# A change to a kernel

A Trainium2 kernel in raw Bass. Each change is traced through the code before it is run; then its result is given, and at the end why.

## The inputs

From the reference program:

~~~python
kernel_name = 'mk_metaformer_d2_conv_nchw128_r2_4f5443'
~~~

The reference program's inputs, by name, type and shape:

~~~text
x: float32 [16, 64, 36, 100]
L0_conv_w_d: float32 [64, 64, 1, 9]
L0_conv_w_u: float32 [64, 64, 1, 9]
L0_conv_w_r: float32 [64, 64, 9, 1]
L0_conv_w_l: float32 [64, 64, 9, 1]
L0_ffn_gate_w: float32 [32, 64]
L0_ffn_gate_b: float32 [32]
L0_ffn_weight1: float32 [32, 65, 256]
L0_ffn_weight2: float32 [32, 257, 64]
L1_conv_w_d: float32 [64, 64, 1, 9]
L1_conv_w_u: float32 [64, 64, 1, 9]
L1_conv_w_r: float32 [64, 64, 9, 1]
L1_conv_w_l: float32 [64, 64, 9, 1]
L1_ffn_W: float32 [64, 64]
L1_ffn_V: float32 [64, 64]
L1_ffn_gamma: float32 [64]
L1_ffn_beta: float32 [64]
~~~

## The kernel

This version passes the check below. Parts that the changes do not touch are left out, as marked.

~~~python
import concourse.bass as bass
from concourse import mybir
from contextlib import ExitStack
B, C, H, W = 16, 64, 36, 100
HB = B // 2
S = H * W
HP, WP = H // 2, W // 2
SLOT = S // 2
HALF = (HB + 1) * SLOT
KT = 9
OFFS = (0, -2, -1, 1, 2)
NO = len(OFFS)
CH_ROWS = 4
CH = CH_ROWS * W
NCH = H // CH_ROWS
UNIT = 2 * CH
RING = 3
SQUARES = 8
TOKEN_SQUARES = 6
LANDED = 2 * 16
E, D1, HID, D2, TOPK = 32, C + 1, 256, 257, 8
NG = 4
TC = 120
NTC = S // TC
XT_BLOCKS = 4
XT_BATCHES = 2 * NTC // XT_BLOCKS
EDGE = 1
SPLIT_TAPS = 2 * 2 * NO * 128
SPLIT_LINES = 4 * HB * (WP + 2 * EDGE)
LEFT = SPLIT_TAPS + SPLIT_LINES
SEG = 30
BODY = 4
FILL_T = 5
FILLS = SEG // FILL_T
EPS_C, EPS_T, EPS_BN = 1e-6, 1e-5, 1e-5
GONE = -3e38
def metaformer(nc, x, conv_w, gate_w, gate_b, weight1, weight2, rnn_w, rnn_v, gamma, beta, out, t_dram, x1_dram, x2_dram):
    fp32, fp32r = mybir.dt.float32, mybir.dt.float32r
    ALU = mybir.AluOpType
    ACT = mybir.ActivationFunctionType
    ds = bass.ds
    with ExitStack() as ctx:
        def sb(name, shape):
            return ctx.enter_context(nc.sbuf_tensor(name, shape, fp32))
        def sem(name):
            return ctx.enter_context(nc.semaphore(name))
        img = sb("img", [128, 2 * HALF])
        with nc.sbuf_tensor("split", [128, SPLIT_TAPS + SPLIT_LINES], fp32r) as split:
            pass
        xl = sb("xl", [128, 2 * NTC * 128])
        ring = sb("ring", [128, RING * UNIT])
        sums = sb("sums", [128, RING * UNIT])
# ... lines 53 to 55 left out
        spread32 = sb("spread32", [128, 5 * 128])
        row_squares = [xl[:, j * CH:(j + 1) * CH] for j in range(SQUARES)]
        token_squares = [taps[:, j * CH:(j + 1) * CH] for j in range(TOKEN_SQUARES)]
        tt = sb("tt", [TC, 2 * XT_BLOCKS * 128])
# ... lines 60 to 72 left out
        graw = sb("graw", [E, C])
        vt = sb("vt", [65, 64])
        wraw_r = sb("wraw_r", [64, 128])
        wbd = sb("wbd", [128, 128])
        gb = sb("gb", [64, 2])
        bnm = sb("bnm", [128, 16])
        fold = sb("fold", [128, 128])
        warm = sb("warm", [1, 1])
        idle = ctx.enter_context(nc.sbuf_tensor("idle", [128, 512], mybir.dt.bfloat16))
        eps = sb("eps", [128, 5])
        ones = sb("ones", [1, B])
        PS = [ctx.enter_context(nc.psum_tensor(f"ps{i}", [128, 512], fp32)) for i in range(8)]
        def half(buf, h):
            return buf[h * 64:(h + 1) * 64]
        wraw = xl[:, 0:2 * C * KT]
        wt = xl[0:64, 2 * C * KT:2 * C * KT + 2 * KT * 128].rearrange("p (a k s o) -> p a k s o", a=2, k=KT, s=2)
        hidden = xl[:, S + 1024:S + 2048]
        outt = xl[0:64, S + 2048:S + 2560]
        yb = xl[0:65, 0:2 * SEG * B].rearrange("p (s t b) -> p s b t", s=2, b=B)
        x2b = xl[0:64, 1920:3840].rearrange("p (b t) -> p b t", b=B)
        ob = xl[0:64, 3840:5760].rearrange("p (b t) -> p b t", b=B)
        wsc = [xl[:, 5760 + h * 64:5824 + h * 64] for h in range(2)]
        wrow = xl[0:64, 5888:5952]
        stage = [xl[:, 5952 + j * SEG * HB:5952 + (j + 1) * SEG * HB].rearrange("p (t b) -> p t b", b=HB) for j in range(2)]
        swap = [xl[0:64, LEFT + h * HB * WP:LEFT + (h + 1) * HB * WP].rearrange("p (b j) -> p b j", b=HB) for h in range(2)]
        column = [xl[:, LEFT + (2 * WP + h * HP) * HB:LEFT + (2 * WP + (h + 1) * HP) * HB].rearrange("p (b j) -> p b j", b=HB) for h in range(2)]
        taps_part = [split[:, p * 2 * NO * 128:(p + 1) * 2 * NO * 128] for p in range(2)]
        def split_line(h, part):
            n = HB * (WP + 2 * EDGE)
            a = SPLIT_TAPS + (2 * h + part) * n
            return split[:, a:a + n].rearrange("p (b j) -> p b j", b=HB)
        def line_pairs(h, part, a=0, b=WP):
            return split_line(h, part)[:, :, EDGE + a:EDGE + b]
        slots = img[:, :].rearrange("p (z b t) -> p z b t", z=2, b=HB + 1)
        def w1_at(e):
            if e < 28:
                return slots[0:D1, 0, 1 + 2 * (e // 7), (e % 7) * HID:(e % 7 + 1) * HID]
            b, a = (3, e - 28) if e < 31 else (5, 0)
            return slots[0:D1, 1, b, 16 * C + a * HID:16 * C + (a + 1) * HID]
        def w2_at(c, e):
            return slots[:, 1, 1 + 2 * (2 * c + e // 16), (e % 16) * C:(e % 16 + 1) * C]
        def b2_at(e, n=1):
            if e % 16 < 12:
                b, a = (7, 1)[e // 16], 16 * C + (e % 16) * C
            else:
                b, a = 5, 16 * C + HID + (e // 16) * 4 * C + (e % 16 - 12) * C
            return slots[0:1, 1, b, a:a + n * C]
# ... lines 120 to 147 left out
        put_back = [[sem(f"put_back{l}_{h}") for h in range(2)] for l in range(2)]
        top_max, top_found, exp_done, replaced, inverse, kept_top, prob_ready = (
            sem(n) for n in ("top_max", "top_found", "exp_done", "replaced", "inverse", "kept_top", "prob_ready"))
        prob_saved = sem("prob_saved")
        transposed, pool_mm, pool_kept, pool_tr, pool_read = (
            sem(n) for n in ("transposed", "pool_mm", "pool_kept", "pool_tr", "pool_read"))
        tt_ready = [sem(f"tt_ready{j}") for j in range(2)]
        xt_tr, xt_kept = sem("xt_tr"), sem("xt_kept")
        ew_dma, hid_mm, hid_act, eo_mm, outt_ready, lh_tr, lh_ready = (
            sem(n) for n in ("ew_dma", "hid_mm", "hid_act", "eo_mm", "outt_ready", "lh_tr", "lh_ready"))
        rdma, rnn_t, rnn_w_ready, bn_pe, bn_dve, bn_step, rnn_ready = (
            sem(n) for n in ("rdma", "rnn_t", "rnn_w_ready", "bn_pe", "bn_dve", "bn_step", "rnn_ready"))
        bn_std = sem("bn_std")
        pool_done, taps_blank = sem("pool_done"), sem("taps_blank")
        passed = sem("passed")
        step_mm, step_y, seg_done, x2_in, added, out_st = (
            sem(n) for n in ("step_mm", "step_y", "seg_done", "x2_in", "added", "out_st"))
        staged, filled = sem("staged"), sem("filled")
        STEPS = [H - 1, H - 2, W - 1, W - 2]
        LINES0 = [1, H, 2 * H - 1, 2 * H + W - 2]
        STEPS0 = [0, H - 1, 2 * H - 3, 2 * H + W - 4]
        LINES = 2 * H + 2 * W - 4
        assert LINES == LINES0[3] + STEPS[3]
        def nat(t):
            v = t if len(t.shape) == 3 else t.rearrange("b c h w -> b c (h w)")
            return v.rearrange("(h b) c t -> h c b t", h=2)
        def nat_all(t):
            return t.rearrange("b c t -> c b t")
        def rows_view(p, h):
            return img[p[0]:p[1], h * HALF:(h + 1) * HALF].rearrange("p (b r j) -> p b r j", r=H, j=WP)
        def cols_view(p, h):
            return img[p[0]:p[1], h * HALF:(h + 1) * HALF].rearrange("p (b j x) -> p b j x", j=HP, x=W)
        LOW, HIGH, ALL = (0, 64), (64, 128), (0, 128)
        SIDE = (LOW, HIGH)
        FIRST_SLOT = (0, 1)
        def row_of(k):
            return (lambda s: s + 1) if k == 0 else (lambda s: s * -1 + (H - 2))
        def column_x(k, q, u):
            if k == 2:
                return q + WP if u == 0 else q + 1
            return q * -1 + (WP - 1) if u == 0 else q * -1 + (W - 2)
        def each_column(eng, k, step):
            with eng.Fori(0, STEPS[k] // 2) as q:
                for u in range(2):
                    step(q * 2 + u, eng.snap(column_x(k, q, u)))
            if STEPS[k] % 2:
                step(STEPS[k] - 1, column_x(k, STEPS[k] // 2, 0))
        def each_step(eng, k, step):
            n, first = STEPS[k], sum(STEPS[:k])
            with eng.Fori(0, n // 2) as j:
                for u in range(2):
                    step(j * 2 + u, [PS[2 * ((first + u) % 2) + h] for h in range(2)])
            if n % 2:
                step(n - 1, [PS[2 * (first % 2) + h] for h in range(2)])
        SRC = [nat(x), nat(x), nat(t_dram), nat(x1_dram)]
        DST = [None, nat(t_dram), nat(x1_dram), nat(x2_dram)]
        EPS = [EPS_C, EPS_T, EPS_C, EPS_T]
        N2 = 2 * NCH
        def token_pieces(k):
            a, b = k * CH, (k + 1) * CH
            if b <= SLOT:
                return [(0, 0, a, CH)]
            if a >= SLOT:
                return [(0, 1, a - SLOT, CH)]
            return [(0, 0, a, SLOT - a), (SLOT - a, 1, 0, b - SLOT)]
        def slot_tokens(z, b, a, m):
            return slots[:, z, ds(b, 1), a:a + m].rearrange("p b t -> p (b t)")
        def whole(b):
            return slots[:, :, ds(b, 1), :].rearrange("p z b t -> p z (b t)")
        spare = slots[:, :, HB, :]
        def own(eng):
            eng.sem_inc(passed, 1)
        UNITS = NG * NCH
        LAG = NCH + 3
        XC = {0: (0, 1, 2, 4), 2: (0, 1, 2)}
        VAR, MIX, SPREAD32, SPARE = 3, (4, 5), (6, 7), 5
        LAST_SPREAD = (6, 7, 0, 1, 2, 4, 5)
        LAST = (NG - 1) * NCH
        def spread_bank(n, h):
            return SPREAD32[h] if n < LAST else LAST_SPREAD[(2 * (n - LAST) + h) % len(LAST_SPREAD)]
        TOKEN_XC, PRODUCT, MOVE = (0, 1), 2, (4, 5)
        ROUTE_SPREAD = (6, 7, 0, 1)
        TOKENS_LAST = (6, 7, 0, 1, 4, 5)
        KEPT = NCH + 4
        XT_BANKS = (2, 3, 6, 7)
        PT_BANKS = (4, 5)
        PARTS = [range(26, 30), range(22, 26), range(18, 22), range(15, 18), range(11, 15), range(7, 11), range(3, 7), range(0, 3)]
        HALF_PARTS = len(PARTS) // 2
        assert sorted(c for part in PARTS for c in part) == list(range(NTC))
        def first_block(m):
            return 2 * NTC - XT_BLOCKS * (m + 1)
        def by_token(v, c):
            return xl[0:TC, (v * NTC + c) * 128:(v * NTC + c + 1) * 128]
        def batch_of(c):
            return (2 * NTC - 1 - c) // XT_BLOCKS
        def token_spread_bank(i, n, v):
            j = 2 * n + v
            if i == 1:
                return ROUTE_SPREAD[j % len(ROUTE_SPREAD)]
            return SPREAD32[v] if n < LAST else TOKENS_LAST[(j - 2 * LAST) % len(TOKENS_LAST)]
        def by_rows(t, hp):
            return t.rearrange("p (q e j w) -> p q e w j", e=2, j=WP, w=2)[:, :, hp, :, :]
        def kept_tokens(i, n, v):
            g, k = group_of(i, n)
            if i == 1:
                return [(0, xl[:, v * S + k * CH:v * S + (k + 1) * CH])]
            if v == 0:
                return normed_tokens(i, n, v)
            return [(0, xl[:, n % KEPT * CH:(n % KEPT + 1) * CH])]
        def normed_tokens(i, n, v):
            g, k = group_of(i, n)
            if i == 1:
                return kept_tokens(i, n, v)
            return [(o, slots[:, z, 2 * g + v, a:a + m]) for o, z, a, m in token_pieces(k)]
        def group_of(i, n):
            g, k = n // NCH, n % NCH
            return (g if i != 2 else NG - 1 - g), k
        def unit_of(buf, r):
            return buf[:, r * UNIT:(r + 1) * UNIT]
        def parity_of(t, wp):
            return t.rearrange("p (r j e) -> p r j e", j=WP, e=2)[:, :, :, wp]
        def rows_of(i, n, h):
            g, k = group_of(i, n)
            s0 = FIRST_SLOT[i // 2] + 2 * g
            rows = img[:, h * HALF:(h + 1) * HALF].rearrange("p (b x) -> p b x", b=HB + 1)
            return rows[:, s0:s0 + 2, k * CH // 2:(k + 1) * CH // 2]
        def pair(t):
            return t.rearrange("p (v x) -> p v x", v=2)
        NIT = S // (BODY * SEG)
        SLOT_SEGS = SLOT // SEG
# ... lines 278 to 280 left out
            def tokens(t, n, h):
                g, k = group_of(i, n)
                return t[h, :, 2 * g:2 * g + 2, k * CH:(k + 1) * CH]
            def load(n):
                for h in range(2):
                    sp.dma_start(pair(half(unit_of(ring, n % RING), h)), tokens(SRC[i], n, h)).then_inc(st.loaded[n % RING], 16)
# ... lines 287 to 302 left out
        def load_w1(sp, e0, n):
            slot = slots[0:D1, 0, 1 + 2 * (e0 // 7), 0:n * HID] if e0 < 28 else slots[0:D1, 1, 3 if n > 1 else 5, 16 * C:16 * C + n * HID]
            sp.dma_start(slot.rearrange("p (e h) -> p e h", e=n),
                         weight1[e0:e0 + n].rearrange("e d h -> d e h")).then_inc(ew_dma, 16)
        def load_b2(sp, e0, n):
            sp.dma_start(b2_at(e0, n).rearrange("p (e o) -> p e o", e=n),
                         weight2[e0:e0 + n, HID:D2, :].rearrange("e p o -> p e o")).then_inc(ew_dma, 16)
        def load_w2(sp, part):
            c, e0 = part // 2, 16 * (part % 2)
            sp.dma_start(slots[:, 1, 1 + 2 * part, 0:16 * C].rearrange("p (e o) -> p e o", e=16),
                         weight2[e0:e0 + 16, c * 128:(c + 1) * 128, :].rearrange("e p o -> p e o")).then_inc(ew_dma, 16)
# ... lines 314 to 326 left out
        def sp_taps(sp, l):
            for q in range(4):
                sp.dma_start(half(wraw, q % 2)[:, (q // 2) * C * KT:(q // 2 + 1) * C * KT],
                             conv_w[4 * l + q].rearrange("o i a b -> o (i a b)")).then_inc(wdma[l], 16)
        @block.sync
        def _(sp):
# ... lines 333 to 347 left out
            with sp.Fori(0, NIT) as i:
                sp.dma_start(x2b, nat_all(x2_dram)[:, :, ds(i * (BODY * SEG), BODY * SEG)]).then_inc(x2_in, 16)
                sp.wait_ge(added, i * BODY + (BODY + 2))
                sp.dma_start(nat_all(out.rearrange("b c h w -> b c (h w)"))[:, :, ds(i * (BODY * SEG), BODY * SEG)],
                             ob).then_inc(out_st, 16)
            sp.wait_ge(out_st, 16 * (NIT + 1))
        def stage_segment(pool, j, z, t):
            own(pool)
            pool.tensor_copy(stage[j].rearrange("p t b -> p b t"), slots[:, z, 0:HB, ds(t, SEG)]).then_inc(staged, 1)
        @block.gpsimd
        def _(pool):
            done = [0]
            def alone(ins):
                done[0] += 1
                ins.then_inc(pool_done, 1)
                pool.wait_ge(pool_done, done[0])
# ... lines 364 to 396 left out
            with pool.Fori(0, SLOT_SEGS // 2 - 1) as q:
                for j in range(2):
                    pool.wait_ge(filled, q * 2 + (j + 1))
                    stage_segment(pool, j, 0, q * (2 * SEG) + (j + 2) * SEG)
            with pool.Fori(0, SLOT_SEGS // 2) as q:
                for j in range(2):
                    pool.wait_ge(filled, q * 2 + (SLOT_SEGS - 1 + j))
                    stage_segment(pool, j, 1, q * (2 * SEG) + j * SEG)
            pool.wait_ge(filled, 2 * SLOT_SEGS - 1)
            stage_segment(pool, 0, 0, 0)
        def pe_taps(pe, l):
            pe.wait_ge(wdma[l], 64)
            wk = wraw.rearrange("p (a i k) -> p a k i", a=2, k=KT)
            for a in range(2):
                for k in range(KT):
                    if a == 1 and k % 4 == 0:
                        pe.wait_ge(wcp[l], k // 4 + 1)
                    last = pe.transpose(PS[4 + k // 4][0:64, (k % 4) * 128:(k % 4 + 1) * 128], wk[:, a, k, :], ident[:, :])
                    if k % 4 == 3 or k == KT - 1:
                        last.then_inc(wtr[l], 1)
# ... lines 417 to 432 left out
        def spread_one(pe, i, n, h, bank):
            st, g, k = ln[i], n // NCH, n % NCH
            p, q = 2 * (k // 2), 2 * (k % 2) + h
            pe.matmul(PS[bank][:, 0:CH], spread32[32 * q:32 * q + 32, p * 64:p * 64 + 128],
                      rstd[32 * q:32 * q + 32, (g % 2) * CH:(g % 2 + 1) * CH], start=True, stop=True).then_inc(st.spread, 1)
        def pe_token_norm(pe, i):
            st = ln[i]
            def move(n):
                for hp in range(2):
                    if n:
                        pe.wait_ge(st.summed, 2 * n + hp - 1)
                    for h in range(2):
                        last = pe.matmul(PS[MOVE[hp]][h * 64:(h + 1) * 64, 0:CH], half(ident, hp)[:, hp * 64:(hp + 1) * 64],
                                         half(rows_of(i, n, h), hp), start=True, stop=True)
                    last.then_inc(st.moved, 1)
            def take_mean(n):
                pe.wait_ge(st.summed, 2 * n + 2)
                for v in range(2):
                    j = 2 * n + v
                    if j >= 2:
                        pe.wait_ge(st.kept, j - 1)
                    pe.matmul(PS[TOKEN_XC[v]][:, 0:CH], centre[:, :], unit_of(sums, n % RING)[:, v * CH:(v + 1) * CH],
                              start=True, stop=True).then_inc(st.centred, 1)
            def spread_out(n):
                g, k = n // NCH, n % NCH
# ... lines 458 to 472 left out
            def logits(n):
                g, k = n // NCH, n % NCH
                if k >= 2:
                    pe.wait_ge(st.taken, n - 1)
                pe.wait_ge(st.normed, 2 * n + 2)
                for v in range(2):
                    for h in range(2):
                        q = 2 * v + h
                        last = pe.matmul(PS[MOVE[k % 2]][q * 32:(q + 1) * 32, 0:CH], half(gate, h)[:, v * 192 + h * 32:v * 192 + h * 32 + 32],
                                         half(xl, h)[:, v * S + k * CH:v * S + (k + 1) * CH], start=True, stop=True)
                last.then_inc(st.mixed, 1)
            def product(n, v):
                j = 2 * n + v
                if j:
                    pe.wait_ge(st.taken, j)
                pe.wait_ge(st.normed, j + 1)
                for o, t in normed_tokens(i, n, v):
                    last = pe.matmul(PS[PRODUCT][:, o:o + t.shape[-1]], wbd[:, :], t, start=True, stop=True)
                last.then_inc(st.mixed, 1)
# ... lines 492 to 530 left out
            def mix(n):
                g, k = group_of(i, n)
                for v in range(2):
                    if n:
                        pe.wait_ge(st.summed, 2 * n + v - 1)
                    for h in range(2):
                        q = 2 * v + h
                        for o, z, a, m in token_pieces(k):
                            last = pe.matmul(PS[MIX[v]][h * 64:(h + 1) * 64, o:o + m], lhw[32 * q:32 * q + 32, g * 64:(g + 1) * 64],
                                             slots[32 * q:32 * q + 32, z, 2 * g, a:a + m], start=True, stop=True)
                    last.then_inc(st.mixed, 1)
# ... lines 542 to 585 left out
        def pe_rows(pe, l, k):
            def step(s, banks):
                for h in range(2):
                    acc = banks[h][:, 0:HB * WP].rearrange("p (b j) -> p b j", b=HB)
                    def products(tap_part, line_part):
                        for d in OFFS:
                            t0 = (k * NO + d + 2) * 128
                            j0, j1 = (0, WP) if abs(d) < 2 else (max(0, -d), min(WP, WP - d))
                            ins = pe.matmul(acc[:, :, j0:j1], taps_part[tap_part][:, t0:t0 + 128],
                                            line_pairs(h, line_part, j0 + d, j1 + d),
                                            start=(tap_part == line_part == 0 and d == OFFS[0]),
                                            stop=(line_part == 1 and d == OFFS[-1]))
                        return ins
                    pe.wait_ge(hi[l][h], s + LINES0[k])
# ... lines 600 to 604 left out
        def pe_columns(pe, l, k):
            with pe.Fori(0, STEPS[k]) as s:
                for h in range(2):
                    acc = PS[h][:, 0:HB * HP].rearrange("p (b j) -> p b j", b=HB)
                    pe.wait_ge(state[l][h], s + LINES0[k])
                    own(pe)
                    for n, d in enumerate(OFFS):
                        lo, hi = max(0, -d), min(HP, HP - d)
                        last = pe.matmul(acc[:, :, lo:hi], taps[:, (k * NO + d + 2) * 128:(k * NO + d + 3) * 128],
                                         column[h][:, :, lo + d:hi + d], start=(n == 0), stop=(n == NO - 1))
                    last.then_inc(conv[l][h], 1)
        def pe_layer(pe, l):
            pe.wait_ge(taps_lo[l], 1)
            pe_rows(pe, l, 0)
            pe_rows(pe, l, 1)
            pe_columns(pe, l, 2)
            pe_columns(pe, l, 3)
        def pooling(pe, g):
            pe.wait_ge(ln[1].std, g + 1)
            for m in range(XT_BATCHES):
# ... lines 625 to 627 left out
                for q in range(XT_BLOCKS - 1, -1, -1):
                    b = first_block(m) + q
                    last = pe.transpose(bank[0:TC, q * 128:(q + 1) * 128], xl[:, b * TC:(b + 1) * TC], ident[:, :])
                last.then_inc(xt_tr, 1)
            def turn(i):
                z = 1 - i // HALF_PARTS
                if i % HALF_PARTS == 0:
                    pe.wait_ge(prob_ready, g * 2 + i // HALF_PARTS + 1)
                if i == 0:
                    pe.wait_ge(ln[1].taken, (g + 1) * NCH)
                if i >= 2:
                    pe.wait_ge(tt_ready[i % 2], g * (len(PARTS) // 2) + (i - 2) // 2 + 1)
                for q, c in enumerate(PARTS[i]):
                    a = c * TC - z * SLOT
                    last = pe.transpose(PS[PT_BANKS[i % 2]][0:TC, q * 128:(q + 1) * 128], slots[:, z, HB, a:a + TC], ident[:, :])
                last.then_inc(transposed, 1)
            def gather(i):
                pe.wait_ge(tt_ready[i % 2], g * (len(PARTS) // 2) + i // 2 + 1)
                pe.wait_ge(xt_kept, g * XT_BATCHES + batch_of(PARTS[i][0]) + 1)
                for q, c in enumerate(PARTS[i]):
                    o = (i % 2 * XT_BLOCKS + q) * 128
                    for v in range(2):
                        last = pe.matmul(PS[0][v * 64:(v + 1) * 64, 0:128], tt[:, o + v * 64:o + (v + 1) * 64], by_token(v, c),
                                         start=(i == 0 and q == 0), stop=(c == PARTS[-1][-1]))
                last.then_inc(pool_mm, 1)
            turn(0)
            for i in range(len(PARTS)):
                if i + 1 < len(PARTS):
                    turn(i + 1)
                gather(i)
            pe.wait_ge(pool_kept, g + 1)
            own(pe)
            pe.transpose(PS[1][:, 0:128], tt_pool, ident[:, :]).then_inc(pool_tr, 1)
            pe.wait_ge(pool_read, g + 1)
        def fill_input(pe, j, part):
            h, t0 = part // FILLS, part % FILLS * FILL_T
            acc = PS[j][0:64, 0:SEG * B].rearrange("p (t b) -> p t b", b=B)
            for c in range(2):
                last = pe.matmul(acc[c * 32:(c + 1) * 32, t0:t0 + FILL_T, h * HB:(h + 1) * HB], wsc[h][:, c * 32:(c + 1) * 32],
                                 stage[j][:, t0:t0 + FILL_T, :], start=(part == 0), stop=True, skip_group_check=True)
            return last
        def keep_clock(pe, n, bank=2):
            pe.matmul(PS[bank][0:32, 0:n], idle[:, 0:32], idle[:, 0:n], start=True, stop=True)
        @block.tensor
        def _(pe):
            pe.wait_ge(consts, 1)
            pe.wait_ge(setup_dma, 80)
            pe.transpose(PS[7][0:C, 0:E], graw[:, :], ident[0:E, 0:E]).then_inc(gate_t, 1)
            pe.wait_ge(rdma, 64)
            pe.wait_ge(gate_ready, 1)
            for a in range(2):
                last = pe.transpose(PS[7][0:64, 64 + a * 64:128 + a * 64], wraw_r[:, a * 64:(a + 1) * 64], ident[0:64, 0:64])
            last.then_inc(rnn_t, 1)
            pe_taps(pe, 0)
            pe.wait_ge(wcp[0], 6)
            pe.wait_ge(centre_ready, 1)
            pe.wait_ge(pick_ready, 1)
            for _ in range(16):
                keep_clock(pe, 512, SPARE)
            pe_row_norm(pe, 0)
            pe_layer(pe, 0)
# ... lines 689 to 692 left out
            for e in range(E):
                for c in range(2):
                    last = pe.matmul(PS[e // 16][:, (e % 16) * 32 + c * 16:(e % 16) * 32 + (c + 1) * 16],
                                     w1_at(e)[:, c * 128:(c + 1) * 128], pv[:, e, :], start=True, stop=True)
                if e % 16 == 15:
                    last.then_inc(hid_mm, 1)
            pe_taps(pe, 1)
            eo = PS[2][0:64, :].rearrange("p (b e) -> p e b", e=E)
            for e in range(E):
                if e % 16 == 0:
                    pe.wait_ge(hid_act, e // 16 + 1)
                for c in range(2):
                    pe.matmul(eo[:, e, :], w2_at(c, e), hidden[:, e * 32 + c * 16:e * 32 + (c + 1) * 16],
                              start=(c == 0), stop=False)
                last = pe.matmul(eo[:, e, :], b2_at(e), ones[:, 0:B], start=False, stop=True)
            last.then_inc(eo_mm, 1)
            pe.wait_ge(outt_ready, 1)
# ... lines 710 to 717 left out
            pe.wait_ge(bn_dve, 1)
            pe.matmul(PS[7][:, 0:1], fold[:, :], bnm[:, 0:1], start=True, stop=True).then_inc(bn_pe, 1)
            pe.wait_ge(bn_dve, 2)
            pe.matmul(PS[7][:, 2:3], fold[:, :], bnm[:, 3:4], start=True, stop=True).then_inc(bn_pe, 1)
            pe.wait_ge(bn_dve, 3)
            pe.transpose(PS[7][0:64, 64:128], wrow, ident[0:64, 0:64])
            pe.transpose(PS[7][0:1, 128:192], bnm[0:64, 8:9], ident[0:64, 0:64]).then_inc(bn_pe, 1)
            pe.wait_ge(rnn_ready, 1)
            pe.wait_ge(staged, 1)
            for part in range(2 * FILLS):
                last = fill_input(pe, 0, part)
            last.then_inc(filled, 1)
            with pe.Fori(0, NIT * BODY // 2) as i:
                for s in range(2):
                    for t in range(SEG):
                        n = s * SEG + t
                        if n == 0:
                            pe.wait_ge(step_y, 2 * SEG)
                            pe.sem_clear(step_y)
                        else:
                            pe.wait_ge(step_y, n)
                        if t == 0:
                            pe.sem_inc(seg_done, 1)
                        prev = yb[:, s, :, t - 1] if t else yb[:, 1 - s, :, SEG - 1]
                        for c in range(2):
                            last = pe.matmul(PS[s][c * 32:(c + 1) * 32, t * B:(t + 1) * B], vt[:, c * 32:(c + 1) * 32],
                                             prev, start=False, stop=True, skip_group_check=True)
                        last.then_inc(step_mm, 1)
                        if t < 2 * FILLS:
                            if t == 0:
                                pe.wait_ge(staged, i * 2 + (s + 2))
                            last = fill_input(pe, 1 - s, t)
                            if t == 2 * FILLS - 1:
                                last.then_inc(filled, 1)
                            keep_clock(pe, 512)
                        else:
                            keep_clock(pe, 512)
                            keep_clock(pe, 256)
            pe.wait_ge(step_y, 2 * SEG)
            pe.sem_inc(seg_done, 1)
        def split_taps(act, l):
            act.wait_ge(taps_ready[l], 1)
            act.wait_ge(ln[2 * l].normed, NG * N2)
            act.activation(taps_part[0], taps[:, 0:2 * NO * 128], ACT.Copy).then_inc(taps_hi[l], 1)
        def act_relayout(act, l):
            SWAPS = 3
            def pair_part(h, side, m, row):
                rows = img[SIDE[side][0]:SIDE[side][1], h * HALF:(h + 1) * HALF].rearrange("p (b m x) -> p b m x", m=HP, x=W)
                s0 = FIRST_SLOT[l]
                return rows[:, s0:s0 + HB, ds(m, 1), row * WP:(row + 1) * WP].rearrange("p b m x -> p b (m x)")
            def exchange(h, m, moves, done):
                for n, (to, frm) in enumerate(moves):
                    if n or not isinstance(done, int):
                        act.wait_ge(relaid[l][h], done + n)
                        own(act)
                    act.activation(to, frm, ACT.Copy).then_inc(relaid[l][h], 1)
            def rows_done(h, count):
                act.wait_ge(state[l][h], count)
                act.wait_ge(lo[l][h], count)
                own(act)
            def swap_pair(m, count, done):
                m = m if isinstance(m, int) else act.snap(m)
                for h in range(2):
                    odd, even = pair_part(h, 0, m, 1), pair_part(h, 1, m, 0)
                    rows_done(h, count)
                    exchange(h, m, ((swap[h], odd), (odd, even), (even, swap[h])), done)
# ... lines 784 to 797 left out
        def act_columns(act, l, k):
            def step(s, x):
                for h in range(2):
                    act.wait_ge(state[l][h], s + (LINES0[k] + 1))
                    own(act)
                    act.activation(column_at(l, h, x), column[h], ACT.Copy).then_inc(put_back[l][h], 1)
            each_column(act, k, step)
        def act_layer(act, l):
            act_relayout(act, l)
            act_columns(act, l, 2)
            act_columns(act, l, 3)
            for h in range(2):
                act.wait_ge(put_back[l][h], 1 + STEPS[2] + STEPS[3])
        def column_at(l, h, x):
            s0 = FIRST_SLOT[l]
            return cols_view(ALL, h)[:, s0:s0 + HB, :, ds(x, 1)].rearrange("p b j x -> p b (j x)")
        def act_row_norm(act, i):
            st = ln[i]
# ... lines 816 to 828 left out
        def take_std(act, i, g):
            st = ln[i]
            act.wait_ge(st.var, 2 * NCH * (g + 1))
            if g >= 2:
                act.wait_ge(st.spread, 2 * NCH * (g - 1))
            act.activation(rstd[:, (g % 2) * CH:(g % 2 + 1) * CH], PS[VAR][:, 0:CH], ACT.Sqrt, bias=eps[:, i:i + 1]).then_inc(st.std, 1)
# ... lines 835 to 862 left out
        def take_logits(act, g, k):
            act.wait_ge(ln[1].mixed, g * NCH + (k + 1))
            for o, z, a, m in token_pieces(k):
                last = act.activation(spare[:, z, a:a + m], PS[MOVE[k % 2]][:, o:o + m], ACT.Identity, bias=gbias[:, 0:1])
            last.then_inc(ln[1].taken, 1)
        def route(act, g):
# ... lines 869 to 877 left out
            for i in range(1, len(PARTS), 2):
                take_transposed(act, g, i, lambda o, a: act.activation(o, a, ACT.Copy))
            act.activation(warm[:, :], ones[0:1, 0:1], ACT.Sqrt if g + 1 < NG else ACT.Gelu)
            act.wait_ge(pool_mm, (g + 1) * len(PARTS))
            act.activation(tt_pool, PS[0][:, 0:128], ACT.Copy).then_inc(pool_kept, 1)
# ... lines 883 to 890 left out
        BEFORE_EXP = 5
        def keep_by_token(act, g, m):
            b = first_block(m)
            act.wait_ge(xt_tr, g * XT_BATCHES + m + 1)
            act.activation(xl[0:TC, b * 128:(b + XT_BLOCKS) * 128], PS[XT_BANKS[m % len(XT_BANKS)]][0:TC, 0:XT_BLOCKS * 128], ACT.Copy
                           ).then_inc(xt_kept, 1)
        def take_transposed(eng, g, i, move):
            n, o = len(PARTS[i]) * 128, i % 2 * XT_BLOCKS * 128
            eng.wait_ge(transposed, g * len(PARTS) + i + 1)
            if i >= 2:
                eng.wait_ge(pool_mm, g * len(PARTS) + i - 1)
            move(tt[:, o:o + n], PS[PT_BANKS[i % 2]][0:TC, 0:n]).then_inc(tt_ready[i % 2], 1)
        @block.scalar
        def _(act):
# ... lines 905 to 913 left out
                act.activation(hidden[:, j * 512:(j + 1) * 512], PS[j][:, :], ACT.Gelu).then_inc(hid_act, 1)
            act.wait_ge(taps_ready[1], 1)
            act_row_norm(act, 2)
            split_taps(act, 1)
            act_layer(act, 1)
            act_token_norm(act, 3)
            act.wait_ge(bn_pe, 2)
            act.activation(bnm[0:64, 4:5], PS[7][0:64, 2:3], ACT.Sqrt, bias=eps[0:64, 4:5]).then_inc(bn_std, 1)
            act.wait_ge(rnn_ready, 1)
            act.activation(warm[:, :], ones[0:1, 0:1], ACT.Sigmoid)
            with act.Fori(0, NIT) as i:
                for s in range(BODY):
                    act.wait_ge(added, i * BODY + (s + 1))
                    for t in range(SEG):
                        n = s * SEG + t
                        act.wait_ge(step_mm, n + 1)
                        if n == BODY * SEG - 1:
                            act.sem_clear(step_mm)
                        act.activation(yb[0:64, s % 2, :, t], PS[s % 2][0:64, t * B:(t + 1) * B], ACT.Sigmoid).then_inc(step_y, 1)
        def dve_taps(dve, l):
            for a in range(2):
                for j, (k0, k1) in enumerate(((0, 4), (4, 8), (8, 9))):
                    dve.wait_ge(wtr[l], a * 3 + j + 1)
                    dve.tensor_copy(wt[:, a, k0:k1, :, :],
                                    PS[4 + j][0:64, 0:(k1 - k0) * 128].rearrange("p (k s o) -> p k s o", s=2, o=64)
                                    ).then_inc(wcp[l], 1)
            dve.wait_ge(wcp[l], 6)
            if l:
                dve.wait_ge(taps_blank, 1)
            for q in range(4):
                for ip in range(2):
                    for op in range(2):
                        d0, d1 = (-2, 2) if ip == op else (-1, 2) if ip < op else (-2, 1)
                        k0 = 2 * d0 + 4 + ip - op
                        dst = half(taps, ip)[:, q * NO * 128:(q + 1) * NO * 128].rearrange("p (d o c) -> p d o c", d=NO, o=2)
                        last = dve.tensor_copy(dst[:, d0 + 2:d1 + 3, op, :], wt[:, q // 2, k0:k0 + 2 * (d1 - d0) + 1:2, q % 2, :])
            last.then_inc(taps_ready[l], 1)
            dve.wait_ge(taps_ready[l], 1)
        def invert(dve, i, g):
            r0 = rstd[:, (g % 2) * CH:(g % 2 + 1) * CH]
            dve.wait_ge(ln[i].std, g + 1)
            dve.reciprocal(r0, r0).then_inc(ln[i].inverse, 1)
        def unit_free(dve, i, n):
            st, r = ln[i], n % RING
            dve.wait_ge(st.loaded[r], (n // RING + 1) * LANDED)
            if n >= RING:
                dve.wait_ge(st.stored[r], n // RING * LANDED)
                dve.wait_ge(st.centred, 2 * (n - RING) + 2)
        def dve_token_norm(dve, i):
            st = ln[i]
            def total(n):
                unit_free(dve, i, n)
                for hp in range(2):
                    dve.wait_ge(st.moved, 2 * n + hp + 1)
                    moved = PS[MOVE[hp]][:, 0:CH].rearrange("p (q w j) -> p q w j", w=2, j=WP)
                    dve.tensor_tensor(by_rows(unit_of(sums, n % RING), hp), moved, by_rows(unit_of(ring, n % RING), hp), ALU.add
                                      ).then_inc(st.summed, 1)
            def scale(n):
                for v in range(2):
                    dve.wait_ge(st.spread, 2 * n + v + 1)
                    dve.wait_ge(st.kept, 2 * n + v + 1)
                    rs, kept = PS[token_spread_bank(i, n, v)][:, 0:CH], kept_tokens(i, n, v)
                    for o, t in normed_tokens(i, n, v):
                        m = t.shape[-1]
                        source = [c[:, o - a:o - a + m] for a, c in kept if a <= o < a + c.shape[-1]][0]
                        last = dve.tensor_tensor(t, source, rs[:, o:o + m], ALU.mult)
                    last.then_inc(st.normed, 1)
# ... lines 981 to 1003 left out
            def total(n):
                r = n % RING
                unit_free(dve, i, n)
                for v in range(2):
                    dve.wait_ge(st.mixed, 2 * n + v + 1)
                    dve.tensor_tensor(unit_of(sums, r)[:, v * CH:(v + 1) * CH], PS[MIX[v]][:, 0:CH],
                                      unit_of(ring, r)[:, v * CH:(v + 1) * CH], ALU.add).then_inc(st.summed, 1)
            def scale(n):
                for h in range(2):
                    dve.wait_ge(st.spread, 2 * n + h + 1)
                    rows = rows_of(i, n, h)
                    dve.wait_ge(st.kept, 2 * n + h + 1)
                    dve.tensor_tensor(rows, rows, pair(PS[spread_bank(n, h)][:, 0:CH]), ALU.mult).then_inc(st.normed, 1)
# ... lines 1017 to 1036 left out
            def keep_top(z):
                dve.scalar_tensor_tensor(out=spare[:, z], in0=other[:, z], scalar=GONE / 2, in1=whole(2 * g)[:, z],
                                         op0=ALU.is_lt, op1=ALU.mult).then_inc(kept_top, 1)
            def scale(z):
                dve.wait_ge(kept_top, g * 2 + 2 - z)
                if z == 1:
                    dve.wait_ge(inverse, g + 1)
                own(dve)
                dve.tensor_scalar(spare[:, z], spare[:, z], stat[:, 2:3], None, ALU.mult).then_inc(prob_ready, 1)
            def take(i):
                take_transposed(dve, g, i, lambda o, a: dve.tensor_copy(o, a))
# ... lines 1048 to 1055 left out
        def split_low(dve, l, h, line, after):
            dve.wait_ge(hi[l][h], after)
            dve.wait_ge(state[l][h], after)
            own(dve)
            dve.tensor_tensor(line_pairs(h, 1), line, line_pairs(h, 0), ALU.subtract).then_inc(lo[l][h], 1)
        def row_at(l, h, r):
            s0 = FIRST_SLOT[l]
            return rows_view(ALL, h)[:, s0:s0 + HB, ds(r, 1), :].rearrange("p b r j -> p b (r j)")
        def dve_rows(dve, l, k):
            def step(s, banks):
                at = row_of(k)(s) if isinstance(s, int) else dve.snap(row_of(k)(s))
                for h in range(2):
                    acc = banks[h][:, 0:HB * WP].rearrange("p (b j) -> p b j", b=HB)
                    line = row_at(l, h, at)
                    dve.wait_ge(conv[l][h], s + (STEPS0[k] + 1))
                    own(dve)
                    dve.scalar_tensor_tensor(out=line_pairs(h, 0), in0=acc, scalar=0.0, in1=line, op0=ALU.max, op1=ALU.add
                                             ).then_inc(hi[l][h], 1)
                    dve.scalar_tensor_tensor(out=line, in0=acc, scalar=0.0, in1=line, op0=ALU.max, op1=ALU.add
                                             ).then_inc(state[l][h], 1)
                    split_low(dve, l, h, line, s + (LINES0[k] + 1))
            each_step(dve, k, step)
        def dve_columns(dve, l, k):
            def step(s, x):
                for h in range(2):
                    acc = PS[h][:, 0:HB * HP].rearrange("p (b j) -> p b j", b=HB)
                    dve.wait_ge(conv[l][h], s + (STEPS0[k] + 1))
                    dve.wait_ge(put_back[l][h], s + (STEPS0[k] - STEPS0[2] + 1))
                    own(dve)
                    dve.scalar_tensor_tensor(out=column[h], in0=acc, scalar=0.0, in1=column_at(l, h, x), op0=ALU.max, op1=ALU.add
                                             ).then_inc(state[l][h], 1)
            each_column(dve, k, step)
        def dve_layer(dve, l):
# ... lines 1089 to 1091 left out
            for h in range(2):
                for part in range(2):
                    for at in (0, EDGE + WP):
                        dve.tensor_copy(split_line(h, part)[:, :, at:at + EDGE],
                                        pick[:, 0:HB * EDGE].rearrange("p (b j) -> p b j", b=HB))
                line = row_at(l, h, 0)
                dve.tensor_copy(line_pairs(h, 0), line).then_inc(hi[l][h], 1)
# ... lines 1099 to 1103 left out
            for h in range(2):
                dve.wait_ge(relaid[l][h], 3 * HP)
                dve.tensor_copy(column[h], column_at(l, h, 0)).then_inc(state[l][h], 1)
                dve.sem_inc(put_back[l][h], 1)
            dve_columns(dve, l, 2)
            dve_columns(dve, l, 3)
        def bn_take(dve, n, v):
            j = 2 * n + v
            dve.wait_ge(ln[3].mixed, j + 1)
            dve.bn_stats(bns[:, 6 * j:6 * j + 6], PS[PRODUCT][:, 0:CH]).then_inc(ln[3].taken, 1)
        @block.vector
        def _(dve):
# ... lines 1116 to 1124 left out
            for h in range(2):
                dve.tensor_copy(half(wbd, h)[:, h * 64:(h + 1) * 64], PS[7][0:64, 64:128])
            dve.tensor_copy(vt[0:64, :], PS[7][0:64, 128:192]).then_inc(rnn_w_ready, 1)
            dve_taps(dve, 0)
            dve_row_norm(dve, 0)
# ... lines 1130 to 1139 left out
            def link(ins, n):
                ins.then_inc(bn_step, 1)
                dve.wait_ge(bn_step, n)
            dve.wait_ge(ln[3].taken, NG * N2)
            dve.bn_aggr(bnm[:, 0:2], bns[:, :]).then_inc(bn_dve, 1)
            dve.wait_ge(bn_pe, 1)
            link(dve.tensor_tensor(bnm[:, 2:3], bnm[:, 0:1], PS[7][:, 0:1], ALU.subtract), 1)
            dve.scalar_tensor_tensor(out=bnm[:, 3:4], in0=bnm[:, 2:3], scalar=bnm[:, 2:3], in1=bnm[:, 1:2],
                                     op0=ALU.mult, op1=ALU.add).then_inc(bn_dve, 1)
            dve.wait_ge(bn_std, 1)
            link(dve.reciprocal(bnm[0:64, 5:6], bnm[0:64, 4:5]), 2)
            link(dve.tensor_tensor(bnm[0:64, 6:7], bnm[0:64, 5:6], gb[:, 0:1], ALU.mult), 3)
            link(dve.tensor_tensor(bnm[0:64, 7:8], PS[7][0:64, 0:1], bnm[0:64, 6:7], ALU.mult), 4)
            link(dve.tensor_tensor(bnm[0:64, 8:9], gb[:, 1:2], bnm[0:64, 7:8], ALU.subtract), 5)
            dve.tensor_scalar(wrow, wraw_r[:, 0:64], bnm[0:64, 6:7], None, ALU.mult).then_inc(bn_dve, 1)
            for h in range(2):
                link(dve.memset(wsc[h], 0.0), 6 + h)
            link(dve.memset(yb[64:65], 1.0), 8)
            dve.memset(yb[0:64, 1, :, SEG - 1], 0.0).then_inc(step_y, 2 * SEG)
            dve.wait_ge(bn_pe, 3)
            for h in range(2):
                dve.tensor_copy(half(wsc[h], h), PS[7][0:64, 64:128])
            dve.tensor_copy(vt[64:65, :], PS[7][0:1, 128:192]).then_inc(rnn_ready, 1)
            dve.sem_inc(added, 2)
            dve.sem_inc(out_st, 16)
            with dve.Fori(0, NIT) as i:
                dve.wait_ge(x2_in, i * 16 + 16)
                dve.wait_ge(out_st, i * 16 + 16)
                for s in range(BODY):
                    dve.wait_ge(seg_done, i * BODY + (s + 2))
                    dve.tensor_tensor(ob[:, :, s * SEG:(s + 1) * SEG], x2b[:, :, s * SEG:(s + 1) * SEG], yb[0:64, s % 2, :, :],
                                      ALU.add).then_inc(added, 1)
_INS = ['x', 'L0_conv_w_d', 'L0_conv_w_u', 'L0_conv_w_r', 'L0_conv_w_l', 'L0_ffn_gate_w', 'L0_ffn_gate_b', 'L0_ffn_weight1',
        'L0_ffn_weight2', 'L1_conv_w_d', 'L1_conv_w_u', 'L1_conv_w_r', 'L1_conv_w_l', 'L1_ffn_W', 'L1_ffn_V', 'L1_ffn_gamma',
        'L1_ffn_beta']
_OUTS = [((B, C, H, W), 'float32')]
def kernel(**inputs):
# ... lines 1177 to 1179 left out
    from concourse.bass_utils import run_bass_kernel_spmd as _run
    nc = _bacc.Bacc("TRN2", target_bir_lowering=False, num_devices=1)
    arrays, a = {}, {}
    for name in _INS:
        v = _np.ascontiguousarray(inputs[name])
        arrays[f"in_{name}_dram"] = v
        a[name] = nc.dram_tensor(f"in_{name}_dram", v.shape, _mybir.dt.from_np(v.dtype), kind="ExternalInput").ap()
    outs = [nc.dram_tensor(f"out_{i}_dram", shape, _mybir.dt.from_np(_np.dtype(dtype)), kind="ExternalOutput").ap()
            for i, (shape, dtype) in enumerate(_OUTS)]
    scratch = [nc.dram_tensor(f"{n}_dram", (B, C, S), _mybir.dt.float32, kind="Internal").ap() for n in ("t", "x1", "x2")]
# ... lines 1190 to 1195 left out
~~~

## The check

Each version is built for the chip and then run in the instruction-level simulator with its race detector on. The run must end, and the outputs must be finite and agree with the reference within bounds. A version can fail by a data race, a semaphore race, a deadlock, NaN or inf, wrong values, a read of memory that it has not written, or a refusal by the build. The simulator fills memory that was never written with NaN and refuses most reads of bytes that still belong to an earlier tile. The race detector takes semaphore waits and drains, with what follows from them, as order. Queue order serves between TensorE's matmuls and transposes, except in the row-tile case below; on another engine it does not order a compute instruction's write after an earlier compute instruction's read, whatever the distance. It also counts as data races, when nothing orders them, two engines on one PSUM bank and 32-partition quadrant, reads included; two matmuls from different row tiles of one tiling mode into one bank and quadrant; and two Pool instructions in which different Q7 cores both read or both write the same 16 partitions, the cores being counted from each operand's start partition. A wait on an engine's compute instruction covers its earlier compute instructions. Most reads of SBUF or PSUM bytes last written under another tensor's name are refused, padding included.

## Change 1, to the kernel above

~~~diff
--- before.py
+++ after.py
@@ -28,7 +28,7 @@
 SPLIT_TAPS = 2 * 2 * NO * 128
 SPLIT_LINES = 4 * HB * (WP + 2 * EDGE)
 LEFT = SPLIT_TAPS + SPLIT_LINES
-SEG = 30
+SEG = 20
 BODY = 4
 FILL_T = 5
 FILLS = SEG // FILL_T
@@ -89,8 +89,8 @@
         hidden = xl[:, S + 1024:S + 2048]
         outt = xl[0:64, S + 2048:S + 2560]
         yb = xl[0:65, 0:2 * SEG * B].rearrange("p (s t b) -> p s b t", s=2, b=B)
-        x2b = xl[0:64, 1920:3840].rearrange("p (b t) -> p b t", b=B)
-        ob = xl[0:64, 3840:5760].rearrange("p (b t) -> p b t", b=B)
+        x2b = xl[0:64, 1920:1920 + BODY * SEG * B].rearrange("p (b t) -> p b t", b=B)
+        ob = xl[0:64, 3840:3840 + BODY * SEG * B].rearrange("p (b t) -> p b t", b=B)
         wsc = [xl[:, 5760 + h * 64:5824 + h * 64] for h in range(2)]
         wrow = xl[0:64, 5888:5952]
         stage = [xl[:, 5952 + j * SEG * HB:5952 + (j + 1) * SEG * HB].rearrange("p (t b) -> p t b", b=HB) for j in range(2)]
@@ -160,8 +160,8 @@
         bn_std = sem("bn_std")
         pool_done, taps_blank = sem("pool_done"), sem("taps_blank")
         passed = sem("passed")
-        step_mm, step_y, seg_done, x2_in, added, out_st = (
-            sem(n) for n in ("step_mm", "step_y", "seg_done", "x2_in", "added", "out_st"))
+        step_mm, step_y = ([sem(f"{n}{h}") for h in range(2)] for n in ("step_mm", "step_y"))
+        seg_done, x2_in, added, out_st = (sem(n) for n in ("seg_done", "x2_in", "added", "out_st"))
         staged, filled = sem("staged"), sem("filled")
         STEPS = [H - 1, H - 2, W - 1, W - 2]
         LINES0 = [1, H, 2 * H - 1, 2 * H + W - 2]
@@ -661,10 +661,10 @@
             pe.wait_ge(pool_read, g + 1)
         def fill_input(pe, j, part):
             h, t0 = part // FILLS, part % FILLS * FILL_T
-            acc = PS[j][0:64, 0:SEG * B].rearrange("p (t b) -> p t b", b=B)
+            acc = PS[2 * j + h][0:64, 0:SEG * HB].rearrange("p (t b) -> p t b", b=HB)
             for c in range(2):
-                last = pe.matmul(acc[c * 32:(c + 1) * 32, t0:t0 + FILL_T, h * HB:(h + 1) * HB], wsc[h][:, c * 32:(c + 1) * 32],
-                                 stage[j][:, t0:t0 + FILL_T, :], start=(part == 0), stop=True, skip_group_check=True)
+                last = pe.matmul(acc[c * 32:(c + 1) * 32, t0:t0 + FILL_T, :], wsc[h][:, c * 32:(c + 1) * 32],
+                                 stage[j][:, t0:t0 + FILL_T, :], start=(t0 == 0), stop=True, skip_group_check=True)
             return last
         def keep_clock(pe, n, bank=2):
             pe.matmul(PS[bank][0:32, 0:n], idle[:, 0:32], idle[:, 0:n], start=True, stop=True)
@@ -731,29 +731,30 @@
                 for s in range(2):
                     for t in range(SEG):
                         n = s * SEG + t
-                        if n == 0:
-                            pe.wait_ge(step_y, 2 * SEG)
-                            pe.sem_clear(step_y)
-                        else:
-                            pe.wait_ge(step_y, n)
-                        if t == 0:
-                            pe.sem_inc(seg_done, 1)
-                        prev = yb[:, s, :, t - 1] if t else yb[:, 1 - s, :, SEG - 1]
-                        for c in range(2):
-                            last = pe.matmul(PS[s][c * 32:(c + 1) * 32, t * B:(t + 1) * B], vt[:, c * 32:(c + 1) * 32],
-                                             prev, start=False, stop=True, skip_group_check=True)
-                        last.then_inc(step_mm, 1)
-                        if t < 2 * FILLS:
-                            if t == 0:
-                                pe.wait_ge(staged, i * 2 + (s + 2))
-                            last = fill_input(pe, 1 - s, t)
-                            if t == 2 * FILLS - 1:
-                                last.then_inc(filled, 1)
-                            keep_clock(pe, 512)
-                        else:
-                            keep_clock(pe, 512)
-                            keep_clock(pe, 256)
-            pe.wait_ge(step_y, 2 * SEG)
+                        for h in range(2):
+                            if n == 0:
+                                pe.wait_ge(step_y[h], 2 * SEG)
+                                pe.sem_clear(step_y[h])
+                            else:
+                                pe.wait_ge(step_y[h], n)
+                            if t == 0 and h == 1:
+                                pe.sem_inc(seg_done, 1)
+                            images = slice(h * HB, (h + 1) * HB)
+                            prev = yb[:, s, images, t - 1] if t else yb[:, 1 - s, images, SEG - 1]
+                            for c in range(2):
+                                last = pe.matmul(PS[2 * s + h][c * 32:(c + 1) * 32, t * HB:(t + 1) * HB], vt[:, c * 32:(c + 1) * 32],
+                                                 prev, start=False, stop=True, skip_group_check=True)
+                            last.then_inc(step_mm[h], 1)
+                            if h == 0 and t < 2 * FILLS:
+                                if t == 0:
+                                    pe.wait_ge(staged, i * 2 + (s + 2))
+                                last = fill_input(pe, 1 - s, t)
+                                if t == 2 * FILLS - 1:
+                                    last.then_inc(filled, 1)
+                            else:
+                                keep_clock(pe, 256, 4)
+            for h in range(2):
+                pe.wait_ge(step_y[h], 2 * SEG)
             pe.sem_inc(seg_done, 1)
         def split_taps(act, l):
             act.wait_ge(taps_ready[l], 1)
@@ -926,10 +927,12 @@
                     act.wait_ge(added, i * BODY + (s + 1))
                     for t in range(SEG):
                         n = s * SEG + t
-                        act.wait_ge(step_mm, n + 1)
-                        if n == BODY * SEG - 1:
-                            act.sem_clear(step_mm)
-                        act.activation(yb[0:64, s % 2, :, t], PS[s % 2][0:64, t * B:(t + 1) * B], ACT.Sigmoid).then_inc(step_y, 1)
+                        for h in range(2):
+                            act.wait_ge(step_mm[h], n + 1)
+                            if n == BODY * SEG - 1:
+                                act.sem_clear(step_mm[h])
+                            act.activation(yb[0:64, s % 2, h * HB:(h + 1) * HB, t], PS[s % 2 * 2 + h][0:64, t * HB:(t + 1) * HB], ACT.Sigmoid
+                                           ).then_inc(step_y[h], 1)
         def dve_taps(dve, l):
             for a in range(2):
                 for j, (k0, k1) in enumerate(((0, 4), (4, 8), (8, 9))):
@@ -1155,7 +1158,8 @@
             for h in range(2):
                 link(dve.memset(wsc[h], 0.0), 6 + h)
             link(dve.memset(yb[64:65], 1.0), 8)
-            dve.memset(yb[0:64, 1, :, SEG - 1], 0.0).then_inc(step_y, 2 * SEG)
+            for h in range(2):
+                dve.memset(yb[0:64, 1, h * HB:(h + 1) * HB, SEG - 1], 0.0).then_inc(step_y[h], 2 * SEG)
             dve.wait_ge(bn_pe, 3)
             for h in range(2):
                 dve.tensor_copy(half(wsc[h], h), PS[7][0:64, 64:128])
~~~

### Trace

1. Hunks in order.
   - `SEG` goes from 30 to 20. `FILLS` becomes 4, `NIT` 45, `SLOT_SEGS` 90.
   - `x2b` and `ob` widths become `BODY * SEG * B` = 1280 columns of `xl`.
   - `step_mm` and `step_y` become pairs, indexed by image half h.
   - `fill_input` writes `PS[2 * j + h]` in `SEG * HB` = 160 columns, with `start=(t0 == 0)`.
   - The recurrent PE loop runs h = 0, 1 within each t. It uses banks `2 * s + h`, moves `keep_clock` to bank 4 at 256 columns, and increments `seg_done` at h == 1.
   - The ACT loop issues two 8-image Sigmoids per step.
   - The DVE seed memset of `yb` is split in two, each adding 40 to its own `step_y[h]`.

2. Shapes and space. `yb` takes `xl` columns 0:640, `x2b` 1920:3200, `ob` 3840:5120, `wsc` 5760:5888, `wrow` 5888:5952 and `stage` 5952:6272. `xl` has 2*30*128 = 7680 columns. Nothing overlaps, and each resized range lies inside its old one, so whatever freed those bytes before still frees them. SBUF allocations do not grow. 3600 / 80 = 45 and 1800 / 20 = 90 are exact, and 20 / 5 = 4.

3. Does every token get staged with the right parity? The first two stagings are in left-out Pool lines, and the printed loops follow on from segments 0 and 1.
   - First Fori, q = 0..43: t starts at 40 and ends at 43*40 + 60 = 1780, covering segments 2 to 89.
   - Second Fori, q = 0..44: t from 0 to 1780 in z = 1, segments 90 to 179. Segment 90 is even and uses `stage[0]`.
   - The dummy is segment 180, also `stage[0]`.
   
   Waits: segment m needs `filled` >= m - 1. For m = 2 that is 1, for m = 90 it is 89, and for m = 180 it is `2 * SLOT_SEGS - 1` = 179. PE gives 1 before the loop and one per segment. PE's own last wait is `staged` >= 89*2 + 3 = 181, which is 180 segments plus the dummy. Counts agree, with no cycle.

4. Fill contents. Parts 0..3 give h = 0 with t0 = 0, 5, 10, 15; parts 4..7 give h = 1. The output is [32, 5, 8] and moving `stage[j][:, t0:t0 + 5, :]` is [128, 5, 8]. `wsc[h]` is zero outside half h, so image half h lands in bank `2 * j + h`. Could a `start` erase another part's accumulation bits? The Trainium skill, page PSUM, says a first matmul clears bits over the whole bank in the quadrants written. Here each bank has one starting part, and c = 0 and c = 1 write separate quadrants. Later parts meet clear bits in their columns and overwrite. The recurrent matmul with `start=False` then meets set bits and adds. With the old `part == 0`, the h = 1 bank would have kept stale bits; `start=(t0 == 0)` closes that.

5. PE against ACT on PSUM, middle segment s = 1. At t = 0, h = 0, PE waits `step_y[0]` >= 20, so ACT has finished every h = 0 read of bank 0. Part 0 of the next fill then goes to bank 0. ACT may still be reading h = 1 of the previous segment, which is in bank 1. Is bank 1 filled too early? Part 4 is issued at t = 4, after PE's h = 1 wait at t = 0 for 20. That closes it. The same holds for s = 0, where the waits at n = 0 ask for 40 and banks 2 and 3 are filled. Within a segment, PE writes bank `2 * s + h` at t + 1 only after `step_y[h]` counts ACT's read at t; PE's h = 1 matmul beside ACT's h = 0 read uses another bank.

6. `step_y[h]` by number. DVE seeds 40. PE at n = 0 waits 40 and clears. ACT's increment for n = 0 waits `step_mm[h]` >= 1, carried by a PE matmul issued after that clear. PE at n = 39 waits 39, and the next n = 0 waits 40, the full count. After 90 passes the tail waits both at 40. Every wait meets one exact set of increments.

7. `step_mm[h]`. ACT counts n = 0..79. At n = 79 it waits 80, all PE increments of two PE passes, then clears before the Sigmoid. PE's next increment needs `step_y[h]` at 40, which that Sigmoid supplies. The clear is thus ordered before it, separately for each h. No other printed line uses either pair, and no old scalar use remains in the printed text.

8. `seg_done` and `yb`. The increment now sits in h == 1, after both waits. Is half 0 covered there? Its wait at t = 0, h = 0 was passed earlier on the same sequencer. Total is 180 + 1 = 181, and DVE's last wait is 44*4 + 3 + 2 = 181. DVE then reads all 16 images of the finished segment. ACT rewrites `yb[s % 2]` for segment g only after `added` >= g + 1; for g = 2 that is 3, meaning segment 0 was added. PE's reads of `yb[:, 1 - s, images, SEG - 1]` precede the increment that ACT waits on.

9. First `yb` read. `yb[:, 1, images, 19]` is 65 partitions: rows 0:64 from the two memsets, row 64 from `link(dve.memset(yb[64:65], 1.0), 8)`. PE also waits `rnn_ready`, a later DVE instruction than all of them. Moving [65, 8] with `vt` [65, 32] gives [32, 8], matching columns `t * HB`.

10. Are banks 1, 3 and 4 free when the recurrence takes them? Bank 3 was VAR, read by ACT's Sqrt; DVE's `invert` waited `std` before signalling `rnn_ready`. Bank 1 was TOKEN_XC, whose ACT copies DVE waited on through `kept`. Banks 1 and 4 also appear in `TOKENS_LAST`, read by DVE's `scale`, earlier in DVE's queue than `rnn_ready`. PE waits `rnn_ready` before its first fill. During the loop only `keep_clock` touches bank 4, and its full-height row tile clashes with no other tile there. Part of token norm is left out; the printed waits carry the order.

11. SP and output. `added` >= i*4 + 6 equals 2 seeds plus four adds per completed pass. `out_st` ends at 16 * 46. `x2b` is reloaded only after all adds of the pass, and `ob` is rewritten after `out_st` counts the earlier store. The assertions that may sit near `NIT` are left out and are not judged.

12. Balance. No count, bank or byte range fails in the printed lines. The riskiest new access is the fill of bank `2 * (1 - s)` at t = 0 before the h = 1 wait; the `step_y[h]` wait for h = 0 (`n` at s = 1, `2 * SEG` at s = 0), together with the separate bank for h = 1, closes it. The forecast is a pass.

Verdict before the run: it passes the check (chance of passing: 88 in 100).

### Result

The version passed the check. It also gave the right result on a Trainium2 chip.

## Why change 1 passed

A near version failed with a data race:

~~~text
PsumBankConflict: PSUM bank conflict (core 0): Activation READ(ps0) and the earlier PE WRITE(ps0) both use PSUM bank 0, partitions 0-31, and nothing orders them: the earlier instruction is PE instruction #10726 and engine Activation is only synchronized with PE instructions through #10723.
Prior Instruction I-5504 :  PE Matmult out=[dt.float32@ps0_set+8:[[512, 32], [1, 8]]] in=[dt.float32@xl_set+632:[[7680, 65], [1, 8]], dt.float32@vt_set:[[64, 65], [1, 32]]] start_tensor_calc=False stop_tensor_calc=True tile_size=(128, 32) tile_position=(0, 0) 
[cut]
~~~

From that version to this one:

~~~diff
--- before.py
+++ after.py
@@ -662,8 +662,8 @@
         def fill_input(pe, j, part):
             h, t0 = part // FILLS, part % FILLS * FILL_T
-            acc = PS[j][0:64, 0:SEG * B].rearrange("p (t b) -> p t b", b=B)
+            acc = PS[2 * j + h][0:64, 0:SEG * HB].rearrange("p (t b) -> p t b", b=HB)
             for c in range(2):
-                last = pe.matmul(acc[c * 32:(c + 1) * 32, t0:t0 + FILL_T, h * HB:(h + 1) * HB], wsc[h][:, c * 32:(c + 1) * 32],
-                                 stage[j][:, t0:t0 + FILL_T, :], start=(part == 0), stop=True, skip_group_check=True)
+                last = pe.matmul(acc[c * 32:(c + 1) * 32, t0:t0 + FILL_T, :], wsc[h][:, c * 32:(c + 1) * 32],
+                                 stage[j][:, t0:t0 + FILL_T, :], start=(t0 == 0), stop=True, skip_group_check=True)
             return last
         def keep_clock(pe, n, bank=2):
@@ -743,5 +743,5 @@
                             prev = yb[:, s, images, t - 1] if t else yb[:, 1 - s, images, SEG - 1]
                             for c in range(2):
-                                last = pe.matmul(PS[s][c * 32:(c + 1) * 32, t * B + h * HB:t * B + (h + 1) * HB], vt[:, c * 32:(c + 1) * 32],
+                                last = pe.matmul(PS[2 * s + h][c * 32:(c + 1) * 32, t * HB:(t + 1) * HB], vt[:, c * 32:(c + 1) * 32],
                                                  prev, start=False, stop=True, skip_group_check=True)
                             last.then_inc(step_mm[h], 1)
@@ -753,5 +753,5 @@
                                     last.then_inc(filled, 1)
                             else:
-                                keep_clock(pe, 256)
+                                keep_clock(pe, 256, 4)
             for h in range(2):
                 pe.wait_ge(step_y[h], 2 * SEG)
@@ -932,5 +932,5 @@
                             if n == BODY * SEG - 1:
                                 act.sem_clear(step_mm[h])
-                            act.activation(yb[0:64, s % 2, h * HB:(h + 1) * HB, t], PS[s % 2][0:64, t * B + h * HB:t * B + (h + 1) * HB], ACT.Sigmoid
+                            act.activation(yb[0:64, s % 2, h * HB:(h + 1) * HB, t], PS[s % 2 * 2 + h][0:64, t * HB:(t + 1) * HB], ACT.Sigmoid
                                            ).then_inc(step_y[h], 1)
         def dve_taps(dve, l):
~~~

Splitting each step by image half makes ACT's half-0 Sigmoid run beside PE's half-1 matmul. PE's half-1 matmul waits only on `step_y[1]`, so nothing orders it against ACT's half-0 read. Separate banks keep this legal: PE writes `PS[2 * s + h]`, ACT reads `PS[s % 2 * 2 + h]`, and `fill_input` uses `PS[2 * j + h]`. Within one bank, `step_y[h]` and `step_mm[h]` order the two engines.

The near version put both halves in `PS[s]` at disjoint columns. Its message names a PE write at ps0+8 with moving data at xl+632. With 16 images per token, 632 = 39*16 + 8, which is half 1 of slot 1, token 19: the half-1 matmul of n = 0. ACT's read of ps0, likely the half-0 Sigmoid of the same step, was ordered only through PE instruction #10723, not #10726.

The deciding rule, in the message and on the PSUM skill page, is that two engines may not be unordered on one bank and quadrant, even at disjoint columns. The page reports a hardware error and bad data for this; the near version on the chip is not run. The split also gives each half its own opening matmul, through `start=(t0 == 0)`. This version passed both the check and the chip.

The trace in hindsight. The forecast was right. Step 5 decided it: the half-1 matmul beside ACT's half-0 read "uses another bank", exactly the pair the near version lost. The fill at t = 0 that step 12 calls riskiest is a second place the same bank split protects, since ACT may still read half 1 of the previous segment then. The recounts hold: 181 for `staged` and `seg_done`, 179 for the last `filled` wait, 40 for `step_y[h]`, 80 for `step_mm[h]`. Steps 3 and 10 rest partly on left-out Pool and token-norm lines, and step 11 leaves possible assertions unjudged; the pass settles these for this version.

To carry over. When one engine handoff is split into halves with separate semaphores, check whether one engine's access to one half can now overlap the other engine's access to the other half in the same PSUM bank and quadrant; disjoint columns do not protect it. Where the halves move to separate banks, check also that each bank has its own opening matmul.
